# A change to a kernel

A Trainium2 kernel in raw Bass. Each change is traced through the code before it is run; then its result is given, and at the end why.

## The inputs

The reference program's inputs, by name, type and shape:

~~~text
x: float32 [16, 128, 256]
ctx_2048: float32 [16, 128, 256]
L0_xattn_Wq: float32 [512, 256]
L0_xattn_Wk: float32 [256, 64]
L0_xattn_Wv: float32 [256, 64]
L0_xattn_Wsk: float32 [256, 64]
L0_xattn_Wsv: float32 [256, 64]
L0_xattn_Wo: float32 [256, 256]
L0_ffn_w1: float32 [1024, 256]
L0_ffn_w2: float32 [256, 1024]
~~~

## The kernel

This version passes the check below. Parts that the changes do not touch are left out, as marked.

~~~python
from contextlib import ExitStack
import concourse.bass as bass
from concourse import mybir
F32 = mybir.dt.float32
BF16 = mybir.dt.bfloat16
U16 = mybir.dt.uint16
ALU = mybir.AluOpType
ACT = mybir.ActivationFunctionType
AX = mybir.AxisListType
P = 128
HID = 256
H = 32
HK = 8
G = H // HK
D = HID // H
BLK = 32
NI = P // BLK
# ... lines 18 to 21 left out
WIN = WIN_S + WIN_A
NB = 16
NPAIR = NB // 2
DFF = 1024
LN_EPS = 1e-5
Q_EPS = 1e-5
MAGIC = 1.5 * 2.0 ** 23
WINDOW = ((W_SSM, WIN_S + BLK), (BLK, WIN), (0, WIN), (0, WIN))
# ... lines 30 to 32 left out
DATA_ROWS = NCOMB * D
MASK_ROW = 64
SCORE_ROWS = 96
DH = D * HK
# ... lines 37 to 69 left out
    at = MASK_ROW - DATA_ROWS
# ... lines 71 to 78 left out
def xattn_ffn(nc, x_d, ctx_d, wq_d, wk_d, wv_d, wsk_d, wsv_d, wo_d, w1_d, w2_d, qc_d, kc_d, id_d, out_d, v_d):
    with ExitStack() as stack:
        def sb(name, shape, dt=F32):
            return stack.enter_context(nc.sbuf_tensor(name, shape, dt))
        def sem(name):
            return stack.enter_context(nc.semaphore(name))
        def sem2(name):
            return [sem(f"{name}_{i}") for i in range(2)]
        x_all = sb("x_all", [P, NB, HID])
        ctx_in = sb("ctx_in", [P, 2, 2, HID])
        xn = sb("xn", [P, 2, HID])
        act_t = sb("act_t", [P, 4, 2 * P])
# ... lines 91 to 98 stand in the diff
        q_split = sb("q_split", [DH, 3, 2 * NI, G, BLK], BF16)
        q_rest = sb("q_rest", [DH, 2 * NI, G, BLK])
        k_split = sb("k_split", [P, 3, 2, W_SSM + P], BF16)
        k_rest = sb("k_rest", [P, 2, P])
        k_win = sb("k_win", [DH, 3, 2, NI, WIN], BF16)
        q_aug = sb("q_aug", [P, 2, HK, 2, NI, G * BLK], BF16)
        k_aug = sb("k_aug", [P, 2, HK, 2, NI, WIN], BF16)
# ... lines 106 to 110 left out
        probs = sb("probs", [P, 2, 8, 512])
# ... lines 112 to 120 left out
        stats_x1 = sb("stats_x1", [P, NB, 6])
        x1_now = sb("x1_now", [P, HID])
        mv1 = sb("mv1", [P, NB, 2])
        mv2 = sb("mv2", [P, NB, 2])
        rstd1 = sb("rstd1", [P, NB])
        rstd2 = sb("rstd2", [P, NB])
# ... lines 127 to 133 stand in the diff
        bank_pv = psum[:, 4, :]
        bank_tr = psum[:, 5, :]
# ... lines 136 to 162 stand in the diff
        ctx_in_s, qk_moved, v_stored, v_staged, m_moved = map(sem2, ("ctx_loaded", "qk_moved", "v_stored", "v_staged", "m_moved"))
        (wo_zero, wq_ready, wk_ready, ident_ready, const_ready, v_zero, ln1_stats, ln1_rstd, xn_ready,
         act_t_done, act_t_out, q_proj, q_high, q_rest_s, q_parts, k_proj, k_high, k_rest_s, k_parts,
         v_proj, v_out, v_ready, s_done, s_max, nm_step, nm_ready, nm_t_done, nm_t_out, st_done, exp_done,
         pv_done, den_ready, o_ready, wo_done, x1_ready, ln2_stats, ln2_agg, q_mid, k_mid, bn_step, bn2_step, k_low, turn_done, quotient, x1_kept, ones_ready, rows_step) = (sem(n) for n in (
             "wo_zero", "wq_ready", "wk_ready", "ident_ready", "const_ready", "v_zero", "ln1_stats", "ln1_rstd", "xn_ready",
             "act_t_done", "act_t_out", "q_proj", "q_high", "q_rest_s", "q_parts", "k_proj", "k_high", "k_rest_s",
# ... lines 170 to 180 stand in the diff
            if not isinstance(value, int) or value > 0:
                eng.wait_ge(s, value)
        def token_tile(buf, n):
            if isinstance(n, int):
                return buf[:, n, :]
            return buf[:, bass.ds(n, 1), :].rearrange("p o f -> p (o f)")
        def column(buf, n):
            if isinstance(n, int):
                return buf[:, n:n + 1]
            return buf[:, bass.ds(n, 1)]
        def active(it, p, u):
# ... lines 192 to 195 left out
            return J < NPAIR, 0 <= s < NB, 0 <= s - 1 < NB, 0 <= s - 2 < NB
        def run(eng, body, first=1, last=4):
# ... lines 198 to 200 left out
            with eng.Fori(first, last) as it:
                body(it, 0)
                body(it, 1)
# ... lines 204 to 214 stand in the diff
            sp.dma_start(x_all[:, 0:2, :], x_d[0:2].rearrange("b t d -> t b d")).then_inc(x_first, 16)
            sp.dma_start(ctx_in[:, 0], ctx_d[0:2].rearrange("b t d -> t b d")).then_inc(ctx_in_s[0], 16)
            sp.dma_start(wkv_raw[:, 0:2, 0, :], wsk_d.rearrange("(k p) n -> p k n", p=P)).then_inc(wkv_in, 16)
            sp.dma_start(wkv_raw[:, 2:4, 0, :], wk_d.rearrange("(k p) n -> p k n", p=P)).then_inc(wkv_in, 16)
            sp.dma_start(wkv_raw[:, 0:2, 1, :], wsv_d.rearrange("(k p) n -> p k n", p=P)).then_inc(wkv_in, 16)
            sp.dma_start(wkv_raw[:, 2:4, 1, :], wv_d.rearrange("(k p) n -> p k n", p=P)).then_inc(wkv_in, 16)
            sp.dma_start(x_all[:, 2:NB, :], x_d[2:NB].rearrange("b t d -> t b d")).then_inc(x_rest, 16)
# ... lines 222 to 225 left out
            def tables(par, done):
                for b in range(2):
                    sp.dma_start(q_aug[DATA_ROWS:ALL_ROWS, par, :, b].rearrange("p h i q -> p h (i q)").bitcast(U16),
                                 qc_d).then_inc(done, 16)
                sp.dma_start(k_aug[DATA_ROWS:ALL_ROWS, par].rearrange("p h b i w -> p (h b) (i w)").bitcast(U16),
                             kc_d.unsqueeze(1).to_broadcast([CONST_ROWS, 2 * HK, NI * WIN])).then_inc(done, 16)
            tables(0, tab_in)
            def body(it, p):
                J = 2 * it + p
                if not (isinstance(J, int) and J + 1 >= NPAIR):
                    wait(sp, act_t_done, 2 * J)
# ... lines 237 to 242 stand in the diff
                    wait(sp, st_done, 8 * (2 * J - 2))
                    for r in range(NCOMB):
                        sp.dma_start(q_aug[D * r:D * r + D, p].rearrange("d h b i q -> d (h b i q)"),
                                     q_split[:, Q_PART[r]].rearrange("p n g q -> p (n g q)")).then_inc(qk_moved[p], 16)
                    wait(sp, k_parts, J + 1)
                    for r in range(NCOMB):
                        sp.dma_start(k_aug[D * r:D * r + D, p].rearrange("d h b i w -> d (h b i w)"),
# ... lines 250 to 256 left out
                    stage = v_stage[:].rearrange("p l b n -> p l (b n)")
                    for src in range(2):
                        sp.dma_start(stage[64 * src:64 * src + 64, 0:3, :],
                                     v_rows(p, src, [[V_ROW, 2 * BLK], [BLK * V_ROW, NI - 1], [1, V_ROW]])).then_inc(v_staged[p], 16)
                    for half in range(2):
                        part = stage[64 * half:64 * half + 64]
                        sp.dma_start(part[:, 3, :], v_d[p, :, 0:BLK, :]).then_inc(v_staged[p], 16)
# ... lines 264 to 275 stand in the diff
                    n = 2 * it + p
# ... lines 277 to 283 stand in the diff
                wait(pe, xn_ready, 2 * J + b + 1)
                wait(pe, ctx_in_s[p], 16 * (it + 1))
                wait(pe, act_t_out, 2 * J + b)
                wait(pe, nm_t_out, 2 * J - 2)
                for c in range(4):
                    src = ctx_in[:, p, b, :] if c < 2 else xn[:, b, :]
                    mm = pe.transpose(bank_tr[:, c * P:(c + 1) * P], src[:, (c % 2) * P:(c % 2 + 1) * P], ident[:])
                mm.then_inc(act_t_done, 1)
            def project_q(c, J):
# ... lines 293 to 295 left out
                for k in range(4):
                    mm = pe.matmul(bank_q[:, 256 * c:256 * c + 256], wq[:, k, c, :], act_t[:, k, :],
# ... lines 298 to 362 left out
            PIECES = [(0, 0, 1, 0), (0, 1, 2, 0), (0, 2, 3, 0), (0, 3, 1, 1), (1, 0, 2, 1), (1, 1, 3, 1),
                      (1, 2, 0, 2), (1, 3, 2, 3), (1, 3, 3, 4)]
            def values(n, par_v, par_p, b, t, J):
# ... lines 366 to 370 left out
                for c in range(4):
# ... lines 372 to 377 left out
                    mm = pe.matmul(out, sta, mov, start=(n == 0), stop=(n == len(PIECES) - 1), skip_group_check=True,
# ... lines 379 to 381 left out
            def project_out(t, J):
                wait(pe, o_ready, START + t + 1)
                wait(pe, q_rest_s, min(J + 1, NPAIR) if isinstance(J, int) else J + 1)
                wait(pe, x1_ready, START + t)
                for g in range(G):
                    mm = pe.matmul(bank_q[:, 0:HID], o_t[:, g, :], wo[:, g, :], start=(g == 0), stop=(g == G - 1))
                mm.then_inc(wo_done, 1)
            def body(it, p):
                J = 2 * it + p
                for u in range(2):
# ... lines 392 to 397 stand in the diff
                        if k < 8 and has_s:
                            scores(k, s, 1 - p, u)
                        if 1 <= k <= 3 and has_v:
                            for n in range(3 * k - 3, 3 * k):
                                values(n, p, u, u, pv, J)
                        if u == 0 and has_a:
# ... lines 404 to 409 left out
                        if u == 1 and has_a and k == 3:
                            project_v(J)
                        if k >= 4 and has_t:
# ... lines 413 to 455 stand in the diff
                            sta = xq_t[:, n, k, :]
                        else:
                            sta = xq_t[:, bass.ds(n, 1), k, :].rearrange("p o t -> p (o t)")
# ... lines 459 to 487 stand in the diff
            act.dma_start(wq_raw[:], wq_d.rearrange("(k p) n -> p k n", p=P)).then_inc(wq_in, 16)
            act.wait_ge(wo_zero, 1)
# ... lines 490 to 493 left out
            def body(it, p):
# ... lines 495 to 530 left out
                for u in range(2):
                    has_a, has_s, has_t, has_v = active(it, p, u)
                    s = 2 * J - 2 + u
                    for k in range(1, 12):
                        if u == 0 and has_a and k in (1, 2):
                            empty_transposes(k - 1)
                        if u == 0 and has_a and k == 4:
                            high_part_of_q()
                        if u == 0 and has_a and k == 5:
                            high_part_of_k()
                        if u == 1 and has_a and k == 3:
                            v_from_bank()
                        if has_t and k >= 4:
# ... lines 544 to 598 stand in the diff
                nc.gpsimd.tensor_scalar(dst[:, n0:n1], mv[:, n0:n1, 1], LN_EPS, None, ALU.add).then_inc(step, 1)
                pool.wait_ge(step, base)
                nc.gpsimd.tensor_tensor(dst[:, n0:n1], dst[:, n0:n1], neg_half[:, n0:n1], ALU.pow).then_inc(done, 1)
            pool.wait_ge(ln1_stats, 2)
            rstd(rstd1, mv1, 0, 2, bn_step, ln1_rstd, 1)
# ... lines 604 to 609 left out
            for e in range(2):
                for c in range(4):
                    nc.gpsimd.memset(mains[:, :, 2 * c + e, 16 + 8 * e:24 + 8 * e], 1.0)
                for left in range(3):
                    own = lefts[:, :, left, :, 16 + 8 * e:24 + 8 * e]
                    last = nc.gpsimd.tensor_scalar(own, own, 1.0, rows_of[:, left, e:e + 1], ALU.mult, ALU.add)
# ... lines 616 to 623 stand in the diff
                wait(pool, v_staged[K], 96 * (it + (p + 1) // 2))
                wait(pool, pv_done, START + 2 * J - 4)
                for e in range(2):
                    for i in range(3):
                        src = v_stage[:, i].rearrange("p b (c e d) -> p b c e d", c=4, e=2)[:, :, :, e, :]
                        dst = v_main[:, K, :, i].rearrange("p b (c e) m -> p b c e m", e=2)[:, :, :, e, 8 * e:8 * e + 8]
                        nc.gpsimd.tensor_tensor(dst, src, ones[:, 0:64].rearrange("p (b c d) -> p b c d", b=2, c=4), ALU.mult)
                    for left in range(3):
                        src = v_stage[:, 3 + min(left, 1)].rearrange("p b (c e d) -> p b c e d", c=4, e=2)[:, :, :, e, :]
                        last = nc.gpsimd.tensor_scalar(v_left[:, K, :, left, :, 8 * e:8 * e + 8], src,
                                                       rows_of[:, left, e:e + 1], None, ALU.mult)
                last.then_inc(v_ready, 1)
            def body(it, p):
                J = 2 * it + p
                if not isinstance(J, int) or J < NPAIR:
# ... lines 639 to 645 left out
                    nc.gpsimd.tensor_tensor(q_split[:, 2].rearrange("p n g q -> p (n g q)"), flat, mid,
                                            ALU.subtract).then_inc(q_parts, 1)
                    wait(pool, k_rest_s, J + 1)
                    wait(pool, k_parts, J)
                    nc.gpsimd.tensor_tensor(k_split[:, 1, 0, W_SSM:], k_rest[:, 0, :], ones[:], ALU.mult)
                    nc.gpsimd.tensor_scalar(k_split[:, 1, 1, W_SSM:], k_rest[:, 1, :], 1.0, None, ALU.mult).then_inc(k_mid, 1)
# ... lines 652 to 680 stand in the diff
                nc.vector.bn_stats(stats[:], x_all[:, n, :]).then_inc(nm_step, 1)
                dve.wait_ge(nm_step, 2 + n)
                nc.vector.bn_aggr(mv1[:, n, :], stats[:]).then_inc(ln1_stats, 1)
                dve.wait_ge(ln1_stats, n + 1)
# ... lines 685 to 777 left out
            def body(it, p):
                J = 2 * it + p
                for u in range(2):
                    has_a, has_s, has_t, has_v = active(it, p, u)
                    s = 2 * J - 2 + u
# ... lines 783 to 799 stand in the diff
                            rest_of_k(J)
                    if has_s:
# ... lines 802 to 881 stand in the diff
    import numpy as _np
    import concourse.bacc as _bacc
# ... lines 884 to 901 left out
~~~

## The check

Each version is built for the chip and then run in the instruction-level simulator with its race detector on. The run must end, and the outputs must be finite and agree with the reference within bounds. A version can fail by a data race, a semaphore race, a deadlock, NaN or inf, wrong values, a read of memory that it has not written, or a refusal by the build. The simulator fills memory that was never written with NaN and refuses most reads of bytes that still belong to an earlier tile.

## Change 1, to the kernel above

~~~diff
--- before.py
+++ after.py
@@ -91,8 +91,10 @@
         ident = sb("ident", [P, P])
         ident_b = sb("ident_b", [P, P], BF16)
         ones = sb("ones", [P, P])
-        wq_raw = sb("wq_raw", [P, 4, HID])
-        wq = sb("wq", [P, 4, 2, P])
+        magics = sb("magics", [P, 64])
+        wq_both = sb("wq_both", [P, 2, 4, HID])
+        wq_raw = wq_both[:, 0]
+        wq = wq_both[:, 1].rearrange("p k (c m) -> p k c m", c=2)
         wkv_raw = sb("wkv_raw", [P, 4, 2, HK * D])
         wk = sb("wk", [P, 4, HK * D])
         wo = sb("wo", [P, G, HID])
@@ -127,7 +129,10 @@
         small = sb("small", [P, 24])
         rows_of = sb("rows_of", [P, 3, 2])
         neg_half = sb("neg_half", [P, NB])
-        ffn_s = sb("ffn_s", [P, 4, NB])
+        nmr2 = sb("nmr2", [P, NB])
+        w1_t = sb("w1_t", [P, 2, DFF], BF16)
+        w2_t = sb("w2_t", [P, 8, HID], BF16)
+        ffn_s = sb("ffn_s", [P, 5, NB])
         psum = stack.enter_context(nc.psum_tensor("psum", [P, 8, 512], F32))
         bank_s = [psum[:, 0, :], psum[:, 1, :]]
         bank_t = [psum[:, 2, :], psum[:, 3, :]]
@@ -136,27 +141,23 @@
         bank_q = psum[:, 6, :]
         bank_k = psum[:, 7, :]
         bank_tr_b = bank_tr.bitcast(BF16)
-        k0 = k_aug[:, 0].rearrange("p a b c d -> p (a b c d)")
+        pr0 = probs[:, 0].rearrange("p a b -> p (a b)")
+        pr1 = probs[:, 1].rearrange("p a b -> p (a b)")
+        w1_raw = pr0[:, 0:2048]
+        w2_raw = pr0[:, 2048:4096]
+        w1_q = pr1[:, 0:1024].bitcast(BF16).rearrange("p (a d) -> p a d", a=8)
+        w2_q = pr1[:, 1024:2048].bitcast(BF16).rearrange("p (a f) -> p a f", a=2)
+        junk = pr1[:, 2048:4096]
+        xn2 = act_t
+        xq = xn[:].rearrange("p b d -> p (b d)").bitcast(BF16).rearrange("p (n d) -> p n d", n=4)
+        xq_t = wq_both[:].rearrange("p a k d -> p (a k d)").bitcast(BF16).rearrange("p (n k t) -> p n k t", n=NB, k=2)
+        q1 = q_aug[:, 1].rearrange("p a b c d -> p (a b c d)")
         k1 = k_aug[:, 1].rearrange("p a b c d -> p (a b c d)")
-        q0 = q_aug[:, 0].rearrange("p a b c d -> p (a b c d)")
-        q1 = q_aug[:, 1].rearrange("p a b c d -> p (a b c d)")
-        pr = probs[:].rearrange("p a b c -> p (a b c)")
-        w1_raw = k0[:, 0:4096].bitcast(F32)
-        w2_raw = k0[:, 4096:8192].bitcast(F32)
-        w1_t = k0[:, 8192:10240].rearrange("p (k f) -> p k f", k=2)
-        w2_t = pr[:, 7168:8192].bitcast(BF16).rearrange("p (f d) -> p f d", f=8)
-        w_tmp = q0[:, 0:4096].bitcast(F32)
-        w1_q = q0[:, 4096:6144].rearrange("p (a d) -> p a d", a=8)
-        w2_q = q0[:, 6144:8192].rearrange("p (a f) -> p a f", a=2)
-        xn2 = k1[:, 0:8192].bitcast(F32).rearrange("p (n d) -> p n d", n=NB)
-        xq = pr[:, 5120:7168].bitcast(BF16).rearrange("p (n d) -> p n d", n=NB)
         h_act = q1[:, 0:4096].bitcast(F32).rearrange("p (s f) -> p s f", s=2)
         h_rnd = q1[:, 4096:8192].bitcast(F32).rearrange("p (s f) -> p s f", s=2)
-        h_q = pr[:, 0:1024].bitcast(BF16).rearrange("p (s f) -> p s f", s=2)
-        h_t = pr[:, 1024:2048].bitcast(BF16).rearrange("p (s f t) -> p s f t", s=2, f=8)
-        xq_t = pr[:, 2048:4096].bitcast(BF16).rearrange("p (n k t) -> p n k t", n=NB, k=2)
-        y_out = pr[:, 4096:4608].rearrange("p (s d) -> p s d", s=2)
-        junk = pr[:, 0:2048]
+        h_q = k1[:, 0:2048].rearrange("p (s f) -> p s f", s=2)
+        h_t = k1[:, 2048:4096].rearrange("p (s f t) -> p s f t", s=2, f=8)
+        y_out = k1[:, 4096:5120].bitcast(F32).rearrange("p (s d) -> p s d", s=2)
         x_first, x_rest, id_in, tab_in, wq_in, wkv_in, wo_in = (sem(n) for n in (
             "x_first", "x_rest", "id_in", "tab_in", "wq_in", "wkv_in", "wo_in"))
         tab2_in, w12_in = sem("tab2_in"), sem("w12_in")
@@ -170,11 +171,14 @@
              "k_parts", "v_proj", "v_out", "v_ready", "s_done", "s_max", "nm_step", "nm_ready", "nm_t_done", "nm_t_out",
              "st_done", "exp_done", "pv_done", "den_ready", "o_ready", "wo_done", "x1_ready", "ln2_stats", "ln2_agg", "q_mid", "k_mid",
              "bn_step", "bn2_step", "k_low", "turn_done", "quotient", "x1_kept", "ones_ready", "rows_step"))
-        (w_sq, w_sum, w_rms, w_rms2, w_tmp_s, w_quant, w_trans, w_trans_out, ln2_rstd, ln2_step, xq_ready, xq_trans, xq_t_out,
-         h_done, h_gelu, h_max, h_scale_s, h_round, h_quant, h_trans, h_t_out, y_mm, y_ready) = (sem(n) for n in (
-             "w_sq", "w_sum", "w_rms", "w_rms2", "w_tmp_s", "w_quant", "w_trans", "w_trans_out", "ln2_rstd", "ln2_step",
-             "xq_ready", "xq_trans", "xq_t_out", "h_done", "h_gelu", "h_max", "h_scale_s", "h_round", "h_quant",
-             "h_trans", "h_t_out", "y_mm", "y_ready"))
+        (w_sq, w_sum, w_ms, w_rms, w_scale, w1_step, w2_step, w1_quant, w2_quant, w_trans, w_trans_out, ln2_step, ln2_factor,
+         xn2_ready, xq_step, xq_scale, xn2_round, xq_ready, xq_trans, xq_t_out,
+         h_done, h_gelu, h_max, h_floor, h_scale, h_round, h_quant, h_undo, h_trans, h_t_act, h_t_dve, y_mm, y_ready) = (
+             sem(n) for n in (
+                 "w_sq", "w_sum", "w_ms", "w_rms", "w_scale", "w1_step", "w2_step", "w1_quant", "w2_quant", "w_trans",
+                 "w_trans_out", "ln2_step", "ln2_factor", "xn2_ready", "xq_step", "xq_scale", "xn2_round", "xq_ready",
+                 "xq_trans", "xq_t_out", "h_done", "h_gelu", "h_max", "h_floor", "h_scale", "h_round", "h_quant",
+                 "h_undo", "h_trans", "h_t_act", "h_t_dve", "y_mm", "y_ready"))
         y_stored = sem2("y_stored")
         START = 1
         def wait(eng, s, value):
@@ -204,11 +208,31 @@
             for it in range(last, 5):
                 body(it, 0)
                 body(it, 1)
+        def run_ffn(step, extra, eng):
+            for i in range(4):
+                step(i // 2, i % 2)
+                extra(i)
+            with eng.Fori(2, NB // 2) as it:
+                step(it, 0)
+                step(it, 1)
+            for i in range(NB, NB + 3):
+                step(i // 2, i % 2)
+        def tile_of(it, p, lag):
+            n = 2 * it + p - lag
+            if isinstance(n, int) and not 0 <= n < NB:
+                return None
+            return n, (p + lag) % 2, it + (p - lag) // 2
         def q_out(gl, c):
             return bank_q[DH * gl:DH * gl + DH, 2 * P * c:2 * P * c + 2 * P].rearrange("p (n q) -> p n q", q=BLK)
         def key_windows(rows, first, blocks, width):
             a = rows[:, :, first:first + width]
             return bass.AP(tensor=a.tensor, offset=a.offset, ap=[a.ap[0], a.ap[1], [BLK, blocks], [1, width]])
+        def ternary(engine, eng, raw, which, dst, stepped, done):
+            engine.tensor_scalar(raw, raw, small[:, 4 + which:5 + which], MAGIC, ALU.mult, ALU.add).then_inc(stepped, 1)
+            eng.wait_ge(stepped, 1)
+            engine.tensor_scalar(raw, raw, MAGIC - 1.0, MAGIC + 1.0, ALU.max, ALU.min).then_inc(stepped, 1)
+            eng.wait_ge(stepped, 2)
+            engine.tensor_scalar(dst.rearrange("p a d -> p (a d)"), raw, MAGIC, None, ALU.subtract).then_inc(done, 1)
         block = stack.enter_context(nc.Block())
         @block.sync
         def _(sp):
@@ -237,6 +261,10 @@
                     sp.dma_start(ctx_in[:, 1 - p], ctx_d[bass.ds(2 * J + 2, 2)].rearrange("b t d -> t b d")).then_inc(
                         ctx_in_s[1 - p], 16)
                 if isinstance(J, int) and J == 0:
+                    sp.dma_start(w1_raw.rearrange("p (a d) -> p a d", a=8), w1_d.rearrange("(a p) d -> p a d", p=P)).then_inc(
+                        w12_in, 16)
+                    sp.dma_start(w2_raw.rearrange("p (a f) -> p a f", a=2), w2_d.rearrange("(a p) f -> p a f", p=P)).then_inc(
+                        w12_in, 16)
                     tables(1, tab2_in)
                 if not (isinstance(J, int) and J >= NPAIR):
                     wait(sp, q_parts, J + 1)
@@ -264,12 +292,6 @@
                         sp.dma_start(part[:, 4, :],
                                      v_d[p, 0:1, BLK * half:BLK * half + BLK, :].to_broadcast([2, BLK, V_ROW])).then_inc(
                                          v_staged[p], 16)
-                if isinstance(J, int) and J == NPAIR:
-                    sp.wait_ge(st_done, 8 * (NB - 2))
-                    sp.dma_start(w1_raw.rearrange("p (a d) -> p a d", a=8), w1_d.rearrange("(a p) d -> p a d", p=P)).then_inc(
-                        w12_in, 16)
-                    sp.dma_start(w2_raw.rearrange("p (a f) -> p a f", a=2), w2_d.rearrange("(a p) f -> p a f", p=P)).then_inc(
-                        w12_in, 16)
             run(sp, body, 1, 3)
             with sp.Fori(0, NB // 2) as it:
                 for p in range(2):
@@ -277,7 +299,7 @@
                     sp.wait_ge(y_ready, n + 1)
                     sp.dma_start(out_d[bass.ds(n, 1)].rearrange("o t d -> (o t) d"), y_out[:, p, :]).then_inc(y_stored[p], 16)
             for p in range(2):
-                sp.wait_ge(y_stored[p], 16 * (NB // 2))
+                sp.wait_ge(y_stored[p], 16 * (START + NB // 2))
         @block.tensor
         def _(pe):
             def transposes(b, it, p, J):
@@ -392,6 +414,9 @@
                     has_a, has_s, has_t, has_v = active(it, p, u)
                     s = 2 * J - 2 + u
                     t, pv = s - 1, s - 2
+                    at = (J, u) if isinstance(J, int) else None
+                    if at == (1, 1):
+                        transpose_weights()
                     if has_s and u == 0:
                         wait(pe, qk_moved[1 - p], 192 * (it + (p + 1) // 2))
                     for k in range(12):
@@ -413,43 +438,62 @@
                             if k == 4:
                                 wait(pe, m_moved[1 - u], 16 * (J if u == 1 else J - 1))
                             scores_t(k - 4, t, (1 - p) if u == 1 else p, 1 - u)
-                        if k == 8 and has_v:
+                        if at == (NPAIR, 1) and k == 4:
+                            transpose_xq(0)
+                        if at == (NPAIR + 1, 0) and k == 4:
+                            transpose_xq(1)
+                        if at == (NPAIR + 1, 1) and k == 4:
+                            transpose_xq(2)
+                        if k == 6 and has_v:
                             project_out(pv, J)
                     if has_s:
                         maxima(s, J)
+                    if at == (0, 0):
+                        pe.wait_ge(w_sq, 2)
+                        pe.matmul(bank_pv[:, 0:2], ones[:], small[:, 0:2], start=True, stop=True).then_inc(w_sum, 1)
+            def transpose_weights():
+                for m in range(4):
+                    if m < 2:
+                        pe.wait_ge(w2_quant, 1)
+                    else:
+                        pe.wait_ge(w1_quant, 1)
+                    wait(pe, w_trans_out, max(m - 2, 0))
+                    dst = psum[:, 2 + m % 3, :].bitcast(BF16)
+                    for a in range(8):
+                        src = w2_q[:, m, P * a:P * a + P] if m < 2 else w1_q[:, a, P * (m - 2):P * (m - 2) + P]
+                        mm = pe.transpose(dst[:, P * a:P * a + P], src, ident_b[:])
+                    mm.then_inc(w_trans, 1)
+                pe.wait_ge(w_trans_out, 4)
+            def transpose_xq(g):
+                pe.wait_ge(xq_ready, g + 1)
+                pe.wait_ge(v_out, NPAIR)
+                wait(pe, xq_t_out, g)
+                dst = bank_k.bitcast(BF16)
+                for a in range(8):
+                    mm = pe.transpose(dst[:, P * a:P * a + P], xq[:, a // 2, P * (a % 2):P * (a % 2) + P], ident_b[:])
+                mm.then_inc(xq_trans, 1)
             pe.wait_ge(id_in, 16)
             pe.wait_ge(ident_ready, 1)
             pe.wait_ge(wq_ready, 1)
             pe.wait_ge(wk_ready, 1)
-            pe.wait_ge(v_zero, 1)
             def body_guarded(it, p):
                 J = 2 * it + p
                 if isinstance(J, int) and J == 1:
                     pe.wait_ge(tab_in, 48)
                     pe.wait_ge(wo_in, 128)
+                    pe.wait_ge(v_zero, 1)
                 if isinstance(J, int) and J == 1:
                     pe.wait_ge(tab2_in, 48)
                 body(it, p)
             run(pe, body_guarded)
-            pe.wait_ge(w_sq, 2)
-            pe.matmul(bank_k[:, 0:2], ones[:], small[:, 0:2], start=True, stop=True).then_inc(w_sum, 1)
-            for m in range(4):
-                pe.wait_ge(w_quant, 1 if m < 2 else 2)
-                dst = psum[:, m, :].bitcast(BF16)
-                for a in range(8):
-                    src = w1_q[:, a, P * m:P * m + P] if m < 2 else w2_q[:, m - 2, P * a:P * a + P]
-                    mm = pe.transpose(dst[:, P * a:P * a + P], src, ident_b[:])
-                mm.then_inc(w_trans, 1)
-            for m in range(4):
-                pe.wait_ge(xq_ready, m // 2 + 1)
-                dst = psum[:, 4 + m, :].bitcast(BF16)
-                for a in range(8):
-                    mm = pe.transpose(dst[:, P * a:P * a + P], xq[:, 4 * m + a // 2, P * (a % 2):P * (a % 2) + P], ident_b[:])
-                mm.then_inc(xq_trans, 1)
-            pe.wait_ge(w_trans_out, 4)
-            pe.wait_ge(xq_t_out, 4)
+            pe.wait_ge(s_max, 8 * NB)
+            pe.wait_ge(exp_done, 8 * NB)
+            pe.wait_ge(o_ready, START + NB)
+            pe.wait_ge(x1_ready, START + NB)
+            pe.wait_ge(nm_t_out, NB)
             def up(n, slot):
                 wait(pe, h_gelu, n - 1)
+                wait(pe, xq_t_out, n // 4 + 1 if isinstance(n, int) else 4)
                 for half in range(2):
                     for k in range(2):
                         if isinstance(n, int):
@@ -459,29 +503,31 @@
                         mm = pe.matmul(psum[:, 2 * slot + half, :], sta, w1_t[:, k, 512 * half:512 * half + 512],
                                        start=(k == 0), stop=(k == 1))
                 mm.then_inc(h_done, 1)
+            def turn(n, slot):
+                wait(pe, h_quant, n + 1)
+                wait(pe, h_t_act, n)
+                wait(pe, h_t_dve, n)
+                for f in range(8):
+                    dst = psum[:, 4 + f // 4, :].bitcast(BF16)
+                    mm = pe.transpose(dst[:, P * (f % 4):P * (f % 4) + P], h_q[:, slot, P * f:P * f + P], ident_b[:])
+                mm.then_inc(h_trans, 1)
             def down(n, slot):
-                wait(pe, h_quant, n + 1)
-                wait(pe, h_t_out, n)
-                dst = psum[:, 4, :].bitcast(BF16)
+                wait(pe, h_t_act, n + 1)
+                wait(pe, h_t_dve, n + 1)
+                wait(pe, y_ready, n - 1)
                 for f in range(8):
-                    mm = pe.transpose(dst[:, P * f:P * f + P], h_q[:, slot, P * f:P * f + P], ident_b[:])
-                mm.then_inc(h_trans, 1)
-                wait(pe, h_t_out, n + 1)
-                wait(pe, y_ready, n)
-                for f in range(8):
-                    mm = pe.matmul(psum[:, 6, 0:HID], h_t[:, slot, f, :], w2_t[:, f, :], start=(f == 0), stop=(f == 7))
+                    mm = pe.matmul(psum[:, 6 + slot, 0:HID], h_t[:, slot, f, :], w2_t[:, f, :], start=(f == 0), stop=(f == 7))
                 mm.then_inc(y_mm, 1)
-            def tiles(it):
-                for p in range(2):
-                    down(2 * it + p, p)
-                    up(2 * it + p + 2, p)
-            up(0, 0)
-            up(1, 1)
-            tiles(0)
-            with pe.Fori(1, NB // 2 - 1) as it:
-                tiles(it)
-            down(NB - 2, 0)
-            down(NB - 1, 1)
+            def step(it, p):
+                for lag, stage in ((0, up), (2, turn), (3, down)):
+                    tile = tile_of(it, p, lag)
+                    if tile:
+                        stage(*tile[:2])
+            def extra(i):
+                if i == 3:
+                    transpose_xq(3)
+                    pe.wait_ge(xq_t_out, 4)
+            run_ffn(step, extra, pe)
         @block.scalar
         def _(act):
             act.dma_start(ident[:], id_d).then_inc(id_in, 16)
@@ -544,55 +590,89 @@
                             exponents(k - 4, s - 1, 1 - u)
                     if has_s:
                         max_rows(u, s)
+                    at = (J, u) if isinstance(J, int) else None
+                    if at == (0, 0):
+                        act.wait_ge(w12_in, 32)
+                        nc.scalar.activation(junk, w1_raw, ACT.Square, accum_out=small[:, 0:1]).then_inc(w_sq, 1)
+                        act.wait_ge(w_sq, 1)
+                        nc.scalar.activation(junk, w2_raw, ACT.Square, accum_out=small[:, 1:2]).then_inc(w_sq, 1)
+                    if at == (1, 0):
+                        weights_out()
+                    if at == (NPAIR, 0):
+                        normalise_x1(0)
+                        round_xn2(0)
+                    if at == (NPAIR, 1):
+                        xq_t_from_bank(0)
+                        normalise_x1(1)
+                        round_xn2(1)
+                    if at == (NPAIR + 1, 0):
+                        xq_t_from_bank(1)
+                        normalise_x1(2)
+                        round_xn2(2)
+                    if at == (NPAIR + 1, 1):
+                        xq_t_from_bank(2)
+            def weights_out():
+                for m in range(4):
+                    act.wait_ge(w_trans, m + 1)
+                    src = psum[:, 2 + m % 3, :].bitcast(BF16)
+                    if m < 2:
+                        dst, src = w2_t[:, :, P * m:P * m + P], src.rearrange("p (f d) -> p f d", f=8)
+                    else:
+                        dst = w1_t[:, m - 2, :]
+                    nc.scalar.activation(dst, src, ACT.Copy).then_inc(w_trans_out, 1)
+            def normalise_x1(g):
+                act.wait_ge(ln2_factor, 1 if g < 3 else 2)
+                act.wait_ge(x1_kept, 4 * g + 4)
+                act.wait_ge(v_proj, NPAIR)
+                wait(act, xq_ready, g)
+                for n in range(4 * g, 4 * g + 4):
+                    ins = nc.scalar.activation(xn2[:, n % 4, :], x_all[:, n, :], ACT.Identity, bias=nmr2[:, n:n + 1],
+                                               scale=rstd2[:, n:n + 1])
+                ins.then_inc(xn2_ready, 1)
+            def round_xn2(g):
+                act.wait_ge(xq_scale, g + 1)
+                for n in range(4 * g, 4 * g + 4):
+                    ins = nc.scalar.activation(xn2[:, n % 4, :], xn2[:, n % 4, :], ACT.Identity, bias=magic,
+                                               scale=ffn_s[:, 4, n:n + 1])
+                ins.then_inc(xn2_round, 1)
+            def xq_t_from_bank(g):
+                act.wait_ge(xq_trans, g + 1)
+                nc.scalar.activation(xq_t[:, 4 * g:4 * g + 4].rearrange("p n k t -> p (n k t)"), bank_k.bitcast(BF16),
+                                     ACT.Copy).then_inc(xq_t_out, 1)
+            magic = small[:, 20:21]
             run(act, body)
-            act.wait_ge(w12_in, 32)
-            act.wait_ge(pv_done, START + NB)
-            nc.scalar.activation(junk, w1_raw, ACT.Square, accum_out=small[:, 0:1]).then_inc(w_sq, 1)
-            act.wait_ge(w_sq, 1)
-            nc.scalar.activation(junk, w2_raw, ACT.Square, accum_out=small[:, 1:2]).then_inc(w_sq, 1)
-            act.wait_ge(w_sq, 2)
-            for m in range(4):
-                act.wait_ge(w_trans, m + 1)
-                dst = w1_t[:, m, :] if m < 2 else w2_t[:, :, P * (m - 2):P * (m - 2) + P]
-                src = psum[:, m, :].bitcast(BF16)
-                nc.scalar.activation(dst, src if m < 2 else src.rearrange("p (f d) -> p f d", f=8),
-                                     ACT.Copy).then_inc(w_trans_out, 1)
             def gelu(n, slot):
                 act.wait_ge(h_done, n + 1)
                 wait(act, h_round, n - 1)
                 nc.scalar.activation(h_act[:, slot, :], psum[:, 2 * slot:2 * slot + 2, :].rearrange("p a b -> p (a b)"),
                                      ACT.Gelu, scale=column(ffn_s[:, 1, :], n)).then_inc(h_gelu, 1)
-            def round_and_out(n, slot):
-                act.wait_ge(h_scale_s, n + 1)
-                act.wait_ge(h_gelu, n + 1)
+            def round_h(n, slot):
+                act.wait_ge(h_scale, n + 1)
                 wait(act, h_quant, n - 1)
-                nc.scalar.activation(h_rnd[:, slot, :], h_act[:, slot, :], ACT.Identity, bias=magic[:, 0:1],
+                nc.scalar.activation(h_rnd[:, slot, :], h_act[:, slot, :], ACT.Identity, bias=magic,
                                      scale=column(ffn_s[:, 2, :], n)).then_inc(h_round, 1)
             def transposed_out(n, slot):
                 act.wait_ge(h_trans, n + 1)
                 wait(act, y_mm, n - 1)
-                nc.scalar.activation(h_t[:, slot].rearrange("p f t -> p (f t)"), psum[:, 4, :].bitcast(BF16),
-                                     ACT.Copy).then_inc(h_t_out, 1)
-            magic = small[:, 20:21]
-            act.wait_ge(ln2_rstd, 2)
-            gelu(0, 0)
-            def tiles(it):
-                for p in range(2):
-                    n = 2 * it + p
-                    gelu(n + 1, 1 - p)
-                    round_and_out(n, p)
-                    transposed_out(n, p)
-            tiles(0)
-            with act.Fori(1, NB // 2 - 1) as it:
-                tiles(it)
-            gelu(NB - 1, 1)
-            round_and_out(NB - 2, 0)
-            transposed_out(NB - 2, 0)
-            round_and_out(NB - 1, 1)
-            transposed_out(NB - 1, 1)
+                nc.scalar.activation(h_t[:, slot, 0:4].rearrange("p f t -> p (f t)"),
+                                     psum[:, 4, 0:256].bitcast(BF16), ACT.Copy).then_inc(h_t_act, 1)
+            def step(it, p):
+                for lag, stage in ((0, gelu), (1, round_h), (2, transposed_out)):
+                    tile = tile_of(it, p, lag)
+                    if tile:
+                        stage(*tile[:2])
+            def extra(i):
+                if i == 0:
+                    normalise_x1(3)
+                if i == 1:
+                    round_xn2(3)
+                if i == 3:
+                    xq_t_from_bank(3)
+            run_ffn(step, extra, act)
         @block.gpsimd
         def _(pool):
             nc.gpsimd.memset(wo[:], 0.0).then_inc(wo_zero, 1)
+            nc.gpsimd.memset(magics[:], MAGIC)
             nc.gpsimd.memset(neg_half[:], -0.5).then_inc(const_ready, 1)
             pool.wait_ge(const_ready, 1)
             def rstd(dst, mv, n0, n1, step, done, base):
@@ -616,8 +696,6 @@
             last.then_inc(v_zero, 1)
             pool.wait_ge(v_zero, 1)
             pool.wait_ge(ones_ready, 1)
-            pool.wait_ge(ln1_stats, NB)
-            rstd(rstd1, mv1, 2, NB, bn_step, ln1_rstd, 2)
             def spread_v(it, p):
                 J = 2 * it + p
                 K = 1 - p
@@ -652,29 +730,47 @@
                     wait(pool, k_mid, J + 1)
                     nc.gpsimd.tensor_tensor(k_split[:, 2, :, W_SSM:], k_rest[:], k_split[:, 1, :, W_SSM:],
                                             ALU.subtract).then_inc(k_low, 1)
+                if isinstance(J, int) and J == 0:
+                    pool.wait_ge(ln1_stats, NB)
+                    rstd(rstd1, mv1, 2, NB, bn_step, ln1_rstd, 2)
+                    pool.wait_ge(w_ms, 1)
+                    nc.gpsimd.tensor_tensor(small[:, 4:6], small[:, 2:4], neg_half[:, 0:2], ALU.pow).then_inc(w_rms, 1)
+                    pool.wait_ge(w_rms, 1)
+                    ternary(nc.gpsimd, pool, w1_raw, 0, w1_q, w1_step, w1_quant)
+                if isinstance(J, int) and J == NPAIR:
+                    ln2_factors(0, 12, 1)
                 if not isinstance(J, int) or 1 <= J <= NPAIR:
                     spread_v(it, p)
+                if isinstance(J, int) and J == NPAIR + 1:
+                    ln2_factors(12, NB, 2)
+            def ln2_factors(n0, n1, done):
+                base = 4 * (done - 1)
+                cols = slice(n0, n1)
+                pool.wait_ge(ln2_agg, done)
+                rstd(rstd2, mv2, n0, n1, ln2_step, ln2_step, base + 1)
+                pool.wait_ge(ln2_step, base + 2)
+                nc.gpsimd.tensor_tensor(nmr2[:, cols], mv2[:, cols, 0], rstd2[:, cols], ALU.mult).then_inc(ln2_step, 1)
+                pool.wait_ge(ln2_step, base + 3)
+                nc.gpsimd.tensor_scalar(nmr2[:, cols], nmr2[:, cols], -1.0, None, ALU.mult).then_inc(ln2_step, 1)
+                pool.wait_ge(ln2_step, base + 4)
+                nc.gpsimd.tensor_scalar(nmr2[:, n0:n0 + 1], nmr2[:, n0:n0 + 1], 1.0, None, ALU.mult).then_inc(ln2_factor, 1)
             run(pool, body)
-            pool.wait_ge(ln2_agg, 1)
-            rstd(rstd2, mv2, 0, NB, bn_step, ln2_rstd, 3)
-            pool.wait_ge(w_rms, 1)
-            nc.gpsimd.tensor_tensor(small[:, 4:6], small[:, 2:4], neg_half[:, 0:2], ALU.pow).then_inc(w_rms2, 1)
-            pool.wait_ge(w_rms2, 1)
-            step = 0
-            for n, (raw, dst) in enumerate(((w1_raw, w1_q), (w2_raw, w2_q))):
-                if n:
-                    pool.wait_ge(w_quant, n)
-                nc.gpsimd.tensor_scalar(w_tmp, raw, small[:, 4 + n:5 + n], MAGIC, ALU.mult, ALU.add).then_inc(w_tmp_s, 1)
-                step += 1
-                pool.wait_ge(w_tmp_s, step)
-                nc.gpsimd.tensor_scalar(w_tmp, w_tmp, MAGIC - 1.0, MAGIC + 1.0, ALU.max, ALU.min).then_inc(w_tmp_s, 1)
-                step += 1
-                pool.wait_ge(w_tmp_s, step)
-                nc.gpsimd.tensor_scalar(dst.rearrange("p a d -> p (a d)"), w_tmp, MAGIC, None, ALU.subtract).then_inc(w_quant, 1)
+            def take_magic(n, slot):
+                wait(pool, h_round, n + 1)
+                wait(pool, h_trans, n - 1)
+                nc.gpsimd.tensor_tensor(h_q[:, slot, 0:64], h_rnd[:, slot, 0:64], magics[:], ALU.subtract)
+                nc.gpsimd.tensor_scalar(h_q[:, slot, 64:], h_rnd[:, slot, 64:], MAGIC, None, ALU.subtract).then_inc(h_quant, 1)
+            def step(it, p):
+                tile = tile_of(it, p, 1)
+                if tile:
+                    take_magic(*tile[:2])
+            run_ffn(step, lambda i: None, pool)
         @block.vector
         def _(dve):
             for n, s in enumerate((pv_done, o_ready, wo_done, x1_ready)):
                 nc.vector.memset(small[:, 20 + n:21 + n], MAGIC).then_inc(s, START)
+            for p in range(2):
+                nc.vector.memset(small[:, 8 + p:9 + p], 0.0).then_inc(y_stored[p], 16 * START)
             nc.vector.memset(ones[:], 1.0).then_inc(ones_ready, 1)
             nc.vector.memset(k_split[:], 0.0).then_inc(nm_step, 1)
             def ln1_stats_of(n):
@@ -783,17 +879,28 @@
                     if u == 0 and has_a:
                         normalise(0, J)
                         normalise(1, J)
-                    if isinstance(J, int) and J == 0 and u == 0:
-                        dve.wait_ge(x_rest, 16)
-                        for n in range(2, NB):
-                            ln1_stats_of(n)
+                    at = (J, u) if isinstance(J, int) else None
+                    if at == (NPAIR, 0):
+                        ln2_moments(0, 12)
+                    if at == (NPAIR, 1):
+                        floor_of(0)
+                    if at == (NPAIR + 1, 0):
+                        floor_of(1)
+                    if at == (NPAIR + 1, 1):
+                        floor_of(2)
                     for hk in range(8):
                         if has_s:
                             maximum(hk, s)
-                        if hk == 1 and u == 1 and has_a:
+                        if hk == 3 and u == 1 and has_a:
                             windows_of_k(it, p, J)
                         if hk == 3 and has_v:
                             divide(s - 2)
+                        if hk == 1 and at == (NPAIR, 1):
+                            xq_of(0)
+                        if hk == 4 and at == (NPAIR + 1, 0):
+                            xq_of(1)
+                        if hk == 4 and at == (NPAIR + 1, 1):
+                            xq_of(2)
                         if hk == 5 and u == 0 and has_a:
                             rest_of_q(J)
                         if hk == 7 and u == 0 and has_a:
@@ -802,80 +909,86 @@
                         split_maxima(s, 4 * s + NM0)
                     if has_v:
                         residual(s - 2)
+                    if at == (0, 0):
+                        dve.wait_ge(x_rest, 16)
+                        for n in range(2, NB):
+                            ln1_stats_of(n)
+                        dve.wait_ge(w_sum, 1)
+                        nc.vector.tensor_scalar(small[:, 2:4], bank_pv[:, 0:2], 1.0 / (DFF * HID), Q_EPS, ALU.mult,
+                                                ALU.max).then_inc(w_ms, 1)
+                    if at == (0, 1):
+                        dve.wait_ge(w_rms, 1)
+                        ternary(nc.vector, dve, w2_raw, 1, w2_q, w2_step, w2_quant)
+                        nc.vector.reciprocal(small[:, 6:8], small[:, 4:6]).then_inc(w_scale, 1)
+                    if at == (NPAIR + 1, 1):
+                        ln2_moments(12, NB)
+            def ln2_moments(n0, n1):
+                dve.wait_ge(ln2_stats, n1)
+                for n in range(n0, n1):
+                    last = nc.vector.bn_aggr(mv2[:, n, :], stats_x1[:, n, :])
+                last.then_inc(ln2_agg, 1)
+            def floor_of(g):
+                n = slice(4 * g, 4 * g + 4)
+                dve.wait_ge(xn2_ready, g + 1)
+                dve.wait_ge(w_scale, 1)
+                nc.vector.tensor_reduce(ffn_s[:, 0, n], xn2[:], AX.X, ALU.max, apply_absolute_value=True).then_inc(xq_step, 1)
+                dve.wait_ge(xq_step, 2 * g + 1)
+                nc.vector.tensor_scalar(ffn_s[:, 0, n], ffn_s[:, 0, n], Q_EPS, 1.0 / 127.0, ALU.max, ALU.mult).then_inc(
+                    xq_step, 1)
+                dve.wait_ge(xq_step, 2 * g + 2)
+                nc.vector.tensor_scalar(ffn_s[:, 1, n], ffn_s[:, 0, n], small[:, 6:7], None, ALU.mult)
+                nc.vector.reciprocal(ffn_s[:, 4, n], ffn_s[:, 0, n]).then_inc(xq_scale, 1)
+            def xq_of(g):
+                dve.wait_ge(xn2_round, g + 1)
+                wait(dve, xq_trans, g)
+                nc.vector.tensor_scalar(xq[:].rearrange("p n d -> p (n d)"), xn2[:].rearrange("p n d -> p (n d)"), MAGIC,
+                                        None, ALU.subtract).then_inc(xq_ready, 1)
             run(dve, body)
-            dve.wait_ge(ln2_stats, NB)
-            for n in range(NB):
-                last = nc.vector.bn_aggr(mv2[:, n, :], stats_x1[:, n, :])
-            last.then_inc(ln2_agg, 1)
-            dve.wait_ge(x1_kept, NB)
-            dve.wait_ge(w_sum, 1)
-            nc.vector.tensor_scalar(small[:, 2:4], bank_k[:, 0:2], 1.0 / (DFF * HID), Q_EPS, ALU.mult, ALU.max).then_inc(
-                w_rms, 1)
-            dve.wait_ge(ln2_rstd, 1)
-            dve.wait_ge(ln2_agg, 1)
-            step = 0
-            def chained(ins):
-                nonlocal step
-                step += 1
-                ins.then_inc(ln2_step, 1)
-                dve.wait_ge(ln2_step, step)
-            for half in range(2):
-                n = slice(8 * half, 8 * half + 8)
-                wide = [P, 8, HID]
-                mean, factor = mv2[:, n, 0:1].to_broadcast(wide), rstd2[:, n].unsqueeze(2).to_broadcast(wide)
-                chained(nc.vector.tensor_tensor(xn2[:, n, :], x_all[:, n, :], mean, ALU.subtract))
-                chained(nc.vector.tensor_tensor(xn2[:, n, :], xn2[:, n, :], factor, ALU.mult))
-                chained(nc.vector.tensor_reduce(ffn_s[:, 0, n], xn2[:, n, :], AX.X, ALU.max, apply_absolute_value=True))
-                chained(nc.vector.tensor_scalar(ffn_s[:, 0, n], ffn_s[:, 0, n], Q_EPS, None, ALU.max))
-                chained(nc.vector.reciprocal(ffn_s[:, 3, n], ffn_s[:, 0, n]))
-                chained(nc.vector.tensor_scalar(ffn_s[:, 3, n], ffn_s[:, 3, n], 127.0, None, ALU.mult))
-                chained(nc.vector.tensor_tensor(xn2[:, n, :], xn2[:, n, :], ffn_s[:, 3, n].unsqueeze(2).to_broadcast(wide),
-                                                ALU.mult))
-                nc.vector.tensor_scalar(xq[:, n, :], xn2[:, n, :], MAGIC, MAGIC, ALU.add, ALU.subtract).then_inc(xq_ready, 1)
-            dve.wait_ge(w_rms2, 1)
-            chained(nc.vector.reciprocal(small[:, 6:8], small[:, 4:6]))
-            chained(nc.vector.tensor_scalar(small[:, 16:18], small[:, 6:8], 1.0 / 127.0, None, ALU.mult))
-            nc.vector.tensor_scalar(ffn_s[:, 1, :], ffn_s[:, 0, :], small[:, 16:17], None, ALU.mult).then_inc(ln2_rstd, 1)
-            for m in range(4):
-                dve.wait_ge(xq_trans, m + 1)
-                nc.vector.tensor_copy(xq_t[:, 4 * m:4 * m + 4].rearrange("p n k t -> p (n k t)"),
-                                      psum[:, 4 + m, :].bitcast(BF16)).then_inc(xq_t_out, 1)
+            def largest(n, slot):
+                wait(dve, h_gelu, n + 1)
+                nc.vector.tensor_reduce(column(ffn_s[:, 0, :], n), h_act[:, slot, :], AX.X, ALU.max,
+                                        apply_absolute_value=True).then_inc(h_max, 1)
+            def transposed_out(n, slot):
+                wait(dve, h_trans, n + 1)
+                wait(dve, y_mm, n - 1)
+                nc.vector.tensor_copy(h_t[:, slot, 4:8].rearrange("p f t -> p (f t)"),
+                                      psum[:, 5, 0:256].bitcast(BF16)).then_inc(h_t_dve, 1)
             def scale_of(n, slot):
-                wait(dve, h_gelu, n + 1)
                 am = column(ffn_s[:, 0, :], n)
-                nc.vector.tensor_reduce(am, h_act[:, slot, :], AX.X, ALU.max, apply_absolute_value=True).then_inc(h_max, 1)
-                wait(dve, h_max, 4 * n + 1)
-                nc.vector.tensor_scalar(am, am, Q_EPS, None, ALU.max).then_inc(h_max, 1)
-                wait(dve, h_max, 4 * n + 2)
-                nc.vector.reciprocal(column(ffn_s[:, 2, :], n), am).then_inc(h_max, 1)
-                nc.vector.tensor_scalar(column(ffn_s[:, 3, :], n), am, small[:, 17:18], None, ALU.mult).then_inc(h_max, 1)
-                wait(dve, h_max, 4 * n + 4)
-                nc.vector.tensor_scalar(column(ffn_s[:, 2, :], n), column(ffn_s[:, 2, :], n), 127.0, None,
-                                        ALU.mult).then_inc(h_scale_s, 1)
-            def quantise(n, slot):
-                wait(dve, h_round, n + 1)
-                wait(dve, h_trans, n - 1)
-                nc.vector.tensor_scalar(h_q[:, slot, :], h_rnd[:, slot, :], MAGIC, None, ALU.subtract).then_inc(h_quant, 1)
-            def finish(n, slot, it):
+                wait(dve, h_max, n + 1)
+                nc.vector.tensor_scalar(am, am, Q_EPS, 1.0 / 127.0, ALU.max, ALU.mult).then_inc(h_floor, 1)
+                wait(dve, h_floor, n + 1)
+                nc.vector.reciprocal(column(ffn_s[:, 2, :], n), am).then_inc(h_scale, 1)
+            def finish(n, slot, earlier):
                 wait(dve, y_mm, n + 1)
-                wait(dve, h_max, 4 * n + 4)
-                wait(dve, y_stored[slot], 16 * it)
-                nc.vector.scalar_tensor_tensor(out=y_out[:, slot, :], in0=psum[:, 6, 0:HID], scalar=column(ffn_s[:, 3, :], n),
-                                               in1=token_tile(x_all, n), op0=ALU.mult, op1=ALU.add).then_inc(y_ready, 1)
-            scale_of(0, 0)
-            def tiles(it):
-                for p in range(2):
-                    n = 2 * it + p
-                    scale_of(n + 1, 1 - p)
-                    quantise(n, p)
-                    finish(n, p, it)
-            tiles(0)
-            with dve.Fori(1, NB // 2 - 1) as it:
-                tiles(it)
-            scale_of(NB - 1, 1)
-            for p in range(2):
-                quantise(NB - 2 + p, p)
-                finish(NB - 2 + p, p, NB // 2 - 1)
+                wait(dve, h_undo, n + 1)
+                wait(dve, y_stored[slot], 16 * (START + earlier))
+                nc.vector.scalar_tensor_tensor(out=y_out[:, slot, :], in0=psum[:, 6 + slot, 0:HID],
+                                               scalar=column(ffn_s[:, 3, :], n), in1=token_tile(x_all, n), op0=ALU.mult,
+                                               op1=ALU.add).then_inc(y_ready, 1)
+            def step(it, p):
+                tile = tile_of(it, p, 0)
+                if tile:
+                    largest(*tile[:2])
+                before = tile_of(it, p, 2)
+                if before:
+                    transposed_out(*before[:2])
+                if tile:
+                    scale_of(*tile[:2])
+                last = tile_of(it, p, 3)
+                if last:
+                    finish(*last)
+                if tile:
+                    undo_scale(*tile[:2])
+            def undo_scale(n, slot):
+                nc.vector.tensor_scalar(column(ffn_s[:, 3, :], n), column(ffn_s[:, 0, :], n), small[:, 7:8], None,
+                                        ALU.mult).then_inc(h_undo, 1)
+            def extra(i):
+                if i == 0:
+                    floor_of(3)
+                if i == 2:
+                    xq_of(3)
+            run_ffn(step, extra, dve)
 _INS = ["x", "ctx_2048", "L0_xattn_Wq", "L0_xattn_Wk", "L0_xattn_Wv", "L0_xattn_Wsk", "L0_xattn_Wsv", "L0_xattn_Wo",
         "L0_ffn_w1", "L0_ffn_w2"]
 def kernel(**inputs):
~~~

### Trace

1. Hunks in order.
- Buffers: new `magics`, `nmr2`, `w1_t`, `w2_t`; `wq_both` holds `wq_raw` and `wq`; `ffn_s` has five rows.
- Aliases: raw weights in probs half 0, `w1_q`/`w2_q`/`junk` in half 1, `xn2`=act_t, `xq`=xn, `xq_t`=wq_both, `h_act`/`h_rnd` in q_aug half 1, `h_q`/`h_t`/`y_out` in k_aug half 1.
- Semaphores renamed; helpers `run_ffn`, `tile_of`, `ternary`.
- SP loads weights at J=0; `y_stored` starts at 16.
- PE: weight sum in bank 4 at (0,0), weight transposes in banks 2-4 at (1,1), xq transposes in bank 7, `project_out` at k 6 instead of 8, `v_zero` wait moved to J=1, three-stage FFN.
- ACT, Pool and DVE: matching stages spread over J=0,1,8,9; `windows_of_k` at hk 3; `ln1_stats_of` after the hk loop.

2. Shapes. Half of `probs` is 8*512 = 4096 fp32: 2048 each for the raw weights. `w1_q` is 1024 fp32 = 2048 bf16 = 8*256. `wq_both` is 2048 fp32 = 4096 bf16 = 16*2*128. `xn` gives 1024 bf16 = 4*256. q_aug half 1 is 8*2*4*4*32 = 8192 bf16, filled exactly. k_aug needs 5120 where the old alias took 8192. The growth is about 8.6 KB per partition; WIN and many buffers are left out, so no total can be formed.

3. Does the weight chain deadlock at the start? SP J=0 loads, ACT at the end of (0,0) waits `w12_in` 32 and squares, PE at the end of (0,0) waits `w_sq` 2, then DVE at the end of (0,0) waits `w_sum`, increments `w_ms`; Pool J=0 does the power, `w_rms`; DVE (0,1) and Pool run `ternary`. Each wait looks back to work that the others reach without it. Pool's `ln1_stats, NB` is produced by DVE before its `w_sum` wait. `ones` is read by PE after `xn_ready`, which DVE issues after its memset.

4. Are raw weights overwritten too soon? First exponents are at (1,1), parity `1 - u` = 0. Before that ACT runs `weights_out()` at the end of (1,0), waiting `w_trans` 1..4, and PE only transposes after `w2_quant` and `w1_quant`. Half 1 is first written at (2,0), after all transposes. Bank 2 is reused at m=3 after `w_trans_out` 1, and PE ends with `w_trans_out, 4` before `scores_t`. ACT waiting for PE (1,1) is no cycle: the transposes stand at the top of that turn, and `max_rows` precedes `weights_out`. Layouts: m<2 fills `w2_t[:, :, P*m...]`, m 2 and 3 fill `w1_t[:, 0/1]`; both agree with their use in `down` and `up`.

5. `project_out` at k 6: it waits `q_rest_s` J+1, made at hk 5 with u=0. `maximum(5)` needs scores 5, issued at k 5. Its `o_ready` comes from `divide` at hk 3, needing scores 0..3 and the values of k 1..3. ACT takes `high_part_of_q` at k 4, before `exponents(0)`. Exactly where PE projects q is left out, but it stands ahead of `project_out` within a k turn, and ACT's position makes a later projection implausible. No cycle shows.

6. LN2 early. DVE (8,0) `ln2_moments(0, 12)`: residuals reach s-2 = 11 at (7,1), thus twelve. Pool counts with base 0: 1 after add, 2 after pow, 3, 4, then `ln2_factor`; base 4 for the second call, both matching their waits. Group 0: ACT normalises at the end of (8,0), DVE `floor_of(0)` at the start of (8,1), ACT rounds, `xq_of(0)` at hk 1, PE transposes at k 4, ACT copies out at the end of (8,1). PE needs scores up to 4 first, which DVE frees after `xq_of`; nothing of ACT's end-of-turn copy is needed inside that turn. Groups 1 and 2 repeat at (9,0) and (9,1); `x1_kept` 12 is reached at (7,1).

7. Reused bytes. act_t is overwritten after `v_proj` NPAIR, past PE's last reads. xn is overwritten after `xn2_round`, which follows that. xn2 slots are reused after `xq_ready` g, xq after `xq_trans` g, bank 7 after `v_out` NPAIR and `xq_t_out` g. wq is overwritten after `xq_trans` 1, behind PE's last q projection. The rounding scale is 127 over the maximum; MAGIC is then subtracted into bf16 integers.

8. FFN first trips. i=0: PE up(0), ACT gelu(0) and normalise group 3, DVE scale(0) and `floor_of(3)`. i=1: ACT gelu(1), round_h(0), round_xn2(3). Pool take_magic(0). i=2: PE up(2) on `h_gelu` 1, turn(0); both halves of h_t copied; DVE `xq_of(3)`. i=3: up(3), turn(1), down(0) in bank 6, `transpose_xq(3)` in bank 7, then wait `xq_t_out` 4, met by ACT at i=3 after gelu(3), round_h(2) and transposed_out(1), all already fed. down(1) uses bank 7 only afterwards. No circle.

9. FFN reuse, middle n=8: up waits `h_gelu` 7 (tile 6 read from its banks); gelu waits `h_round` 7, whose scale followed `largest`; round waits `h_quant` 7; take_magic waits `h_trans` 7; turn waits both h_t counts 8; h_t copies wait `y_mm` 7; down waits `y_ready` 7. ACT reads bank 4 and DVE bank 5, so no bank collision. Last: i=18 gives n=15 for down and finish; all counts end at 16. Entry to the banks is guarded by `s_max`, `exp_done`, `o_ready`, `x1_ready`, `nm_t_out`. The k_aug and q_aug halves are written after `h_done`, behind PE's last `scores_t`.

10. y_stored. `finish` for n=1 is at it=2, p=0: earlier = 2+(-3)//2 = 0, wait 16, supplied by the memset's `then_inc(y_stored[p], 16 * START)`. n=2 waits 32, n=15 waits 16*8 = 128; the end waits 144. The order is unique, since stores follow `y_ready`. The Trainium skill's DMA page says a DMA semaphore should be dedicated and zero at its first DMA use; this one is 16 then. The completed full counts still add up, so waits stay meaningful; whether a tool refuses it is not shown.

11. In the loop at it=2, p=0, `wait(pe, y_ready, n - 1)` has a register value 2*2-3-1 = 0. The helper skips only integers, so the wait is emitted, yet a semaphore at least 0 passes at once, and bank 7 was freed by `xq_t_out`. No other register wait falls to zero or below.

12. Operands. Pool's new operands lie in SBUF only. `magics` is set on Pool before the memset that raises `const_ready`, which Pool awaits. `ffn_s[:, 3]` is written before `h_undo`; `small[:, 6:8]` is guarded by `w_scale`. The scales agree: amax/127*rms1 for gelu, amax/127*rms2 at the end. The moved `v_zero` wait still precedes the first values at J=2.

13. Forecast: no definite fault found. The riskiest new access is the raw weights in probs half 0, closed by `act.wait_ge(w_trans, m + 1)` before the first exponents. Residual doubt rests on the pre-raised DMA semaphore, the unseen space total and the hidden projection turn. A pass is expected.

Verdict before the run: it passes the check (chance of passing: 75 in 100).

### Result

The version passed the check.

## Why change 1 passed

A near version failed with a data race:

~~~text
PsumBankConflict: PSUM bank conflict (core 0): Activation READ(psum) and the earlier DVE READ(psum) both use PSUM bank 4, partitions 0-31, and nothing orders them: the earlier instruction is DVE instruction #679 and engine Activation is only synchronized with DVE instructions through #676.
Prior Instruction I-3830 : DVE TensorCopy wait:S[h_trans]>=1 out=[dt.bfloat16@k_aug_set+12800:[[20480, 128], [1, 512]]] in=[dt.bfloat16@psum_set+4608:[[8192, 128], [1, 512]]]  update:S[h_t_dve]++1
[cut]
~~~

From that version to this one:

~~~diff
--- before.py
+++ after.py
@@ -506,9 +506,9 @@
             def turn(n, slot):
                 wait(pe, h_quant, n + 1)
-                wait(pe, h_t_act, n - 1)
-                wait(pe, h_t_dve, n - 1)
-                dst = psum[:, 4 + slot, :].bitcast(BF16)
+                wait(pe, h_t_act, n)
+                wait(pe, h_t_dve, n)
                 for f in range(8):
-                    mm = pe.transpose(dst[:, P * f:P * f + P], h_q[:, slot, P * f:P * f + P], ident_b[:])
+                    dst = psum[:, 4 + f // 4, :].bitcast(BF16)
+                    mm = pe.transpose(dst[:, P * (f % 4):P * (f % 4) + P], h_q[:, slot, P * f:P * f + P], ident_b[:])
                 mm.then_inc(h_trans, 1)
             def down(n, slot):
@@ -656,5 +656,5 @@
                 wait(act, y_mm, n - 1)
                 nc.scalar.activation(h_t[:, slot, 0:4].rearrange("p f t -> p (f t)"),
-                                     psum[:, 4 + slot, 0:256].bitcast(BF16), ACT.Copy).then_inc(h_t_act, 1)
+                                     psum[:, 4, 0:256].bitcast(BF16), ACT.Copy).then_inc(h_t_act, 1)
             def step(it, p):
                 for lag, stage in ((0, gelu), (1, round_h), (2, transposed_out)):
@@ -953,5 +953,5 @@
                 wait(dve, y_mm, n - 1)
                 nc.vector.tensor_copy(h_t[:, slot, 4:8].rearrange("p f t -> p (f t)"),
-                                      psum[:, 4 + slot, 256:512].bitcast(BF16)).then_inc(h_t_dve, 1)
+                                      psum[:, 5, 0:256].bitcast(BF16)).then_inc(h_t_dve, 1)
             def scale_of(n, slot):
                 am = column(ffn_s[:, 0, :], n)
~~~

The easiest place to break is the evacuation of the transposed h tile, where ACT and DVE each copy half at the same time. `turn` writes f 0 to 3 into bank 4 and f 4 to 7 into bank 5, through `dst = psum[:, 4 + f // 4, :]`. ACT then reads only `psum[:, 4, 0:256]` and DVE only `psum[:, 5, 0:256]`. PE refills both banks only after `wait(pe, h_t_act, n)` and `wait(pe, h_t_dve, n)`.

The near version put a whole tile in bank `4 + slot`: ACT read columns 0:256 and DVE 256:512. Its message shows the DVE copy waiting on `h_trans` at 1, from psum offset 4608 in bf16, which is fp32 2304 = 4*512 + 256: tile 0, bank 4, upper half. The Activation instruction is cut from the message; it is likely the `h_t_act` copy. For tile 0 both wait only on `h_trans` (the `y_mm` wait is skipped at n - 1 = -1), so nothing orders them.

The rule stands in the message and on the Trainium skill's PSUM page: two engines may not access one bank and quadrant at once, read against read and disjoint columns included. Before the change ACT alone evacuated the transposed h tile from bank 4. On a chip the near version would risk `PSUM_COLLISION`; neither version was run there.

The trace in hindsight. The forecast was right. Step 9 decided it: "ACT reads bank 4 and DVE bank 5, so no bank collision", together with "turn waits both h_t counts 8". It gave that split only one clause, though the near version fails exactly there.



Step 5 leaned on the left-out place of the q projection, and step 4 on `exponents`, whose body is left out. Steps 2 and 10 left open the space total and a store semaphore already at 16 before its first DMA. The pass settles that the build finds room, that the checker accepts that semaphore, and that no deadlock arises. It settles nothing for the chip.

To carry over. When a PSUM evacuation is split between ACT and DVE and nothing orders the two, check that their halves lie in different banks (or quadrants), since two unordered reads of disjoint columns in one bank and quadrant still conflict. If the tile then takes both banks, check that the next write waits for both engines' latest copies.
